# A change to a kernel

A Trainium2 kernel in raw Bass. Each change is traced through the code before it is run; then its result is given, and at the end why.

## The inputs

From the reference program:

~~~python
kernel_name = 'mk_seq_postln_d1_jaxref_r8_d91f28'
~~~

The reference program's inputs, by name, type and shape:

~~~text
L0_attn_x: float32 [8, 512, 256]
L0_attn_w_qkv: float32 [256, 768]
L0_attn_w_out: float32 [256, 256]
L0_ffn_gate_w: float32 [16, 256]
L0_ffn_gate_b: float32 [16]
L0_ffn_w1: float32 [16, 176, 256]
L0_ffn_b1: float32 [16, 176]
L0_ffn_w2: float32 [16, 256, 176]
L0_ffn_b2: float32 [16, 256]
L0_ffn_w3: float32 [16, 176, 256]
L0_ffn_b3: float32 [16, 176]
L0_ffn_ws1: float32 [352, 256]
L0_ffn_bs1: float32 [352]
L0_ffn_ws2: float32 [256, 352]
L0_ffn_bs2: float32 [256]
L0_ffn_ws3: float32 [352, 256]
L0_ffn_bs3: float32 [352]
~~~

## The kernel

This version passes the check below. Parts that the changes do not touch are left out, as marked.

~~~python
from contextlib import ExitStack
import numpy as np
import concourse.bass as bass
from concourse import mybir
P = 128
B, S, D = 8, 512, 256
HEADS, HD = 16, 16
E, H, HS, TOP_K = 16, 176, 352, 6
KD = D // P
QT = S // P
GH = 4
NG = HEADS // GH
# ... lines 13 to 18 left out
T_ALL = B * S
# ... lines 20 to 35 left out
ST = 3
HALF = 2
HT_TOK = HALF * P
HALVES = T_ALL // HT_TOK
HC1 = 10
T1 = ST * HC1
T_SH = ST * HALVES
# ... lines 43 to 63 left out
    (0, 0): "m", (0, 1): "q0", (0, 2): "k0", (0, 3): "v0", (0, 4): "v1", (0, 5): "q1", (0, 6): "k1", (0, 7): "t0",
    (1, 1): "t1", (1, 2): "m", (1, 4): "p0", (1, 5): "p1",
    (2, 1): "m", (2, 4): "x0", (2, 5): "x1",
    (3, 0): "m", (3, 1): "r", (3, 7): "d",
}
REST_AT = {(0, 2): 0, (0, 3): 1, (0, 6): 2, (0, 7): 3}
PARTS_AT = {(0, 3): 0, (0, 4): 1, (0, 7): 2, (1, 0): 3}
SUM_AT = {(1, 4): 0, (1, 6): 1}
STATS_AT = {(1, 5): 0, (1, 6): 1}
INVERSE_AT = (1, 7)
NORMALIZE_AT = {(2, 1): 0, (2, 2): 1}
ROUTE_AT = {(3, 1): 0, (3, 2): 1, (3, 4): 2, (3, 5): 3, (3, 6): 4}
SOFTMAX_AT = (3, 2)
SHIFT_AT = {(0, 3): 0, (0, 5): 1, (1, 3): 0, (1, 4): 1, (2, 2): 0, (2, 3): 1, (3, 1): 0, (3, 3): 1}
SPLIT_X_AT, LOW_X_AT = (3, 1), (3, 3)
ATTEND_AT = {1: 1, 2: 2, 3: 3}
READ_AT, ROWS_AT, RECIP_AT, NORM_AT, ATTEND_FIRST_AT = 3, 5, 5, 6, 7
PE_ORDER = [
    ["FAPMG", "AFGPM", "FPMGA", "AFPMG", "FAPMG", "FPGAM", "AFGMP", "FPGAM"],
    ["FAPMG", "APFMG", "FPMGA", "FGPMA", "FPGMA", "FGAMP", "PFGMA", "FPGAM"],
    ["FAPMG", "PFAMG", "FPMGA", "PAMFG", "FAMPG", "FPGAM", "AFPMG", "FPGAM"],
    ["PAMFG", "APFMG", "FPMGA", "AFPMG", "FAMGP", "FPGAM", "FPAMG", "FPGAM"],
]
MAXIMA_AHEAD = [
    [1, 2, 2, 1, 2, 2, 0, 0],
    [1, 1, 2, 0, 2, 2, 0, 0],
    [1, 2, 2, 1, 1, 2, 0, 2],
    [1, 2, 2, 1, 1, 2, 0, 0],
]
PROBS_AHEAD = [
    [2, 2, 2, 2, 1, 2, 1, 2],
    [2, 2, 2, 2, 1, 2, 1, 2],
    [1, 2, 1, 2, 1, 2, 1, 2],
    [2, 0, 2, 0, 1, 2, 1, 2],
]
NEXT_BATCH = ("q0", "k0", "q1", "k1", "v0", "v1")
QK = NEXT_BATCH[:4]
BATCH_BEFORE = ("t0", "t1", "p0", "p1", "x0", "x1", "r", "d")
K_BY_ACT = 1
PROLOGUE = ["q0", "k0", "q1", "k1", "v0", "v1", "m"]
EPILOGUE = list(BATCH_BEFORE)
WARM_UP, KEEP_WARM = 16, 8
SCATTERS_AT = {(0, 1): 1, (0, 4): 1, (0, 6): 1}
SCATTERS_AT.update({(1, s): 1 for s in (2, 3, 4, 5)})
SCATTERS_AT.update({(2, s): 1 for s in (0, 1, 2, 3, 6, 7)})
SCATTERS_AT.update({(3, s): 2 if s in (2, 4, 6) else 1 for s in range(SUBS)})
SCATTERS_LAST = {(0, s): 1 for s in (1, 2, 3, 4, 5, 6)}
SCATTERS_LAST.update({(1, s): 1 for s in (0, 2, 3, 4, 5)})
SCATTERS_LAST.update({(2, s): 1 for s in (0, 1, 2, 3, 6, 7)})
SCATTERS_LAST.update({(3, 0): 1, (3, 1): 1, (3, 2): 2, (3, 3): 1, (3, 4): 2})
RANK_AT = (0, 0)
SPLIT_BIAS_AT = {(1 + n // 4, 2 * (n % 4)): n for n in range(8)}
ROWS_TILE = 1
FIRST_W_AT = {(0, 4): 0, (1, 0): 1, (1, 4): 2, (2, 0): 3, (2, 6): 4, (3, 2): 5}
EPILOGUE_AT = {2: ("t0", "t1"), 4: ("p0", "p1"), 6: ("x0", "x1"), 8: ("r",), 10: ("d",)}
NORMALIZE_TILE, SOFTMAX_TILE, STORE_X1_TILE, RANK_TILE = 5, 9, 8, 10
SCATTERS_UP_TO_INVERSE = 9
TABLE_TILES = (11, 12, 14)
PADS_FROM = 14
SCATTERS_FROM = 12
W_ITEMS = ST + E
W_ORDER = (0, 1, 14, 2, 3, 4, 5, 6, 7, 8, 9, 10, 11, 12, 13, 15)
W_ITEM_AT = {2: 6, 4: 7, 6: 8, 9: 9, 12: 10, 14: 11, 16: 12, 18: 13, 20: 14}
W_LOAD_AT = {13: 12, 15: 13, 17: 14}
W_FRONT, W_ON_SP = max(W_ITEM_AT.values()) + 1, min(W_LOAD_AT.values())
LATE_W = W_ITEMS - W_FRONT
LATE_TURNS, END_TURNS = 2, 1
LATE_W_AT = {6 * m + 4 + half: (m, half) for m in range(LATE_W) for half in range(2)}
LATE_LOAD_AT = {6 * m: m for m in range(LATE_W)}
LATE_CHECK = 4
ON_PE = UNROLL * LATE_TURNS
BIAS_LOADS = 4
BIAS_LOAD_AT = {4 * n + 2: n for n in range(BIAS_LOADS)}
END_LOADS = BLOCKS - LAST_BLOCKS - END_TURNS * UNROLL
END_LOAD_AT = {END_LOADS + n: n for n in range(ST + 1)}
END_SPLIT_AT = {END_LOADS + 7 + 2 * i: i for i in range(ST)}
assert END_LOADS >= 4 * (T_ALL // P)
assert all((e - (E - TOP_K)) * T_ALL >= P * (UNROLL * LATE_TURNS + LATE_CHECK) for e in W_ORDER[W_FRONT - ST:])
AFTER_SCORES, AFTER_ATTEND, AFTER_ROUTER, AFTER_RANK, AFTER_TABLES, AFTER_SCATTER = 2, 5, 9, 12, 13, 15
FINAL_ORDER = (10, 0, 1, 11, 2, 3, 12, 4, 5, 13, 6, 7, 14, 8, 9, 15)
# ... lines 144 to 150 stand in the diff
def fills_of(g, s):
    done = sum(FILLS_OF_SUB[g][:s])
    return tuple(range(done, done + FILLS_OF_SUB[g][s]))
def key_of(stage, g=None):
    return [k for k in MISC if MISC[k] == stage and g in (None, k[0])][0]
def has(b, g, stage):
    first, last = isinstance(b, int) and b == 0, isinstance(b, int) and b == B - 1
    if first and stage in BATCH_BEFORE:
        return False
    return not (last and (stage in NEXT_BATCH or (stage == "m" and g == NG - 1)))
MISC_FIRST = [k for k in MISC if has(0, k[0], MISC[k])]
def fill_of(n, b=1):
    return n % 2, (b - 1) * (len(MISC) // 2) + (n + 1) // 2
def fill_no(b, key):
    if isinstance(b, int) and b == 0:
        return fill_of(len(PROLOGUE) + MISC_FIRST.index(key) + 1)
    keys = list(MISC)
    if isinstance(b, int) and b == B - 1:
        keys = [k for k in keys if has(b, k[0], MISC[k])]
    return fill_of(len(PROLOGUE) + len(MISC_FIRST) + keys.index(key) + 1, b)
FILLS_BEFORE_EPILOGUE = (
    len(PROLOGUE) + len(MISC_FIRST) + (B - 2) * len(MISC) + len([k for k in MISC if has(B - 1, k[0], MISC[k])])
)
assert len(MISC) % 2 == 0
def epilogue_fill(stage):
    return fill_of(FILLS_BEFORE_EPILOGUE + EPILOGUE.index(stage) + 1)
def postln_layer(nc, xT, x, wqk, wv, wo, gw, gb, ws, we, be, b13, b2s, out):
    fp32, f32r, bf16 = mybir.dt.float32, mybir.dt.float32r, mybir.dt.bfloat16
    i32, u32 = mybir.dt.int32, mybir.dt.uint32
    ALU, ACT, AX = mybir.AluOpType, mybir.ActivationFunctionType, mybir.AxisListType
    ctx = ExitStack()
    phase_a = ExitStack()
    phase_b, phase_w, phase_z, phase_l, phase_s = ExitStack(), ExitStack(), ExitStack(), ExitStack(), ExitStack()
    def sem(name):
        return ctx.enter_context(nc.semaphore(name))
    def sb(name, shape, dt=fp32, where=ctx):
        return where.enter_context(nc.sbuf_tensor(name, shape, dt))
    def sa(name, shape, dt=fp32):
        return sb(name, shape, dt, phase_a)
    with ctx:
        x1_d = nc.dram_tensor("x1_d", (T_ALL + P, D), fp32).ap()
        z_d = nc.dram_tensor("z_d", (T_ALL + P, D), fp32).ap()
        x1T_d = nc.dram_tensor("x1T_d", (B, P, KD, S), fp32).ap()
        xs_d = nc.dram_tensor("xs_d", (E * CAP + P, PAY), fp32).ap()
        pads_d = nc.dram_tensor("pads_d", (P, PAY), fp32).ap()
        ident = sb("ident", [P, P])
        half_neg = sb("half_neg", [P, 2 * QT])
        stats = sb("stats", [P, QT, 6])
        mean_var = sb("mean_var", [P, QT, 2])
        var_eps = sb("var_eps", [P, QT])
        rstd = sb("rstd", [P, QT])
        bias = sb("bias13", [P, 2, ST])
        b2_rows = sb("b2_rows", [P, D])
        bias_parts = sb("bias_parts", [BIAS_ROWS, UP], bf16)
        one_expert = sb("one_expert", [BIAS_ROWS, E], bf16)
        scan_ones = sb("scan_ones", [P, E])
        expert_no = sb("expert_no", [P, E])
        tables = sb("tables", [1, 4, P], i32)
        block_e = sb("block_e", [P, 2 * P])
        pick = sb("pick", [P, 4, E])
        combine = sb("combine", [P, UNROLL])
        tokens = sb("tokens", [P, UNROLL], u32)
        stack_q, stack_k = [None, None], [None, None]
        stack_q[0] = sa("stack_q0", [P, HEADS, S], bf16)
        stack_k[0] = sa("stack_k0", [P, HEADS, S], bf16)
        parts = [[sa(f"{n}_{p}", [P, 2, S], bf16) for p in ("h", "m", "l")] for n in ("q", "k")]
        rest = sa("rest", [P, 2, S])
        xT_raw = sa("xT_raw", [P, KD, S])
        XT = [sa(f"xT_{n}", [P, KD, S], f32r) for n in ("hi", "lo")]
        WQK = [sa(f"wqk_{n}", [P, KD, 4, P], f32r) for n in ("hi", "lo")]
        WV = [sa(f"wv_{n}", [P, KD, D], f32r) for n in ("hi", "lo")]
        stack_q[1] = sa("stack_q1", [P, HEADS, S], bf16)
        stack_k[1] = sa("stack_k1", [P, HEADS, S], bf16)
        probs = [sa(f"probs{kt}", [P, GH, S - P * kt]) for kt in range(QT)]
        values = [sa(f"values{n}", [P, QT, HEADS, 32]) for n in range(2)]
        ident_bf = sa("ident_bf", [P, P], bf16)
        causal = sa("causal", [P, P], bf16)
        shift = sa("shift", [E, P])
        shift_rest = sa("shift_rest", [E, P])
        shift_parts = [[sa(f"shift_{p}{n}", [E, P], bf16) for p in ("h", "m", "l")] for n in range(2)]
# ... lines 231 to 252 left out
        before = sa("before", [P, P], bf16)
# ... lines 254 to 288 left out
        hidden = [sb(f"hidden{n}", [P, HT_TOK]) for n in range(2)]
        h_hi = [sb(f"h_hi{n}", [P, HT_TOK], f32r) for n in range(2)]
        h_lo = [sb(f"h_lo{n}", [P, HT_TOK], f32r) for n in range(2)]
# ... lines 292 to 308 left out
        x1T_late = [sb(f"x1T_late{n}", [P, KD, HT_TOK]) for n in range(HALVES - HC1 - 1)]
        fin_x = [sb(f"fin_x{n}", [P, HALF, D]) for n in range(HALVES)]
        fin_z = [sb(f"fin_z{n}", [P, HALF, D]) for n in range(HALVES)]
        fin_stats = sb("fin_stats", [P, HALVES, HALF, 6])
        fin_mv = sb("fin_mv", [P, HALVES, HALF, 2])
        fin_var = sb("fin_var", [P, HALVES, HALF])
        fin_rstd = sb("fin_rstd", [P, HALVES, HALF])
        fin_shift = sb("fin_shift", [P, HALVES, HALF])
# ... lines 317 to 394 left out
        h_hi_done = sem("h_hi_done")
        h_lo_done = sem("h_lo_done")
# ... lines 397 to 422 left out
        fin_loaded = [sem(f"fin_loaded{n}") for n in range(HALVES)]
# ... lines 424 to 447 left out
        def weights_at(T):
            return W if T < T1 else W_END
# ... lines 450 to 454 left out
        def split_x1_of(T):
            return T // ST + 1 if T % ST == 1 and T // ST + 1 < HALVES else None
# ... lines 457 to 481 left out
        def bank_of(T):
            return (T + (T >= T1)) % 2
# ... lines 484 to 486 left out
        def _(sp):
# ... lines 488 to 643 left out
            for hc in range(HC1 + 2, HALVES):
# ... lines 645 to 652 left out
            for k in range(HALVES):
                store_final(k)
            sp.wait_ge(out_stored, 16 * HALVES)
        @block.tensor
        def _(pe):
# ... lines 658 to 844 left out
            def shared_up(T):
                t, hc, n = T % ST, T // ST, bank_of(T)
                if T < ST:
                    pe.wait_ge(wt_lo, t + 1)
                if T1 <= T < T1 + ST:
# ... lines 850 to 852 left out
                if T in (T1, T1 + 1):
                    pe.wait_ge(hb_done, BLOCKS - 1 + T - T1)
# ... lines 855 to 862 left out
            def shared_down(T):
                t, hc, n = T % ST, T // ST, bank_of(T)
                pe.wait_ge(h_lo_done, T + 1)
# ... lines 866 to 869 left out
                for j in range(HALF):
                    for m, (a, b) in enumerate(PARTS3):
                        last = nc.tensor.matmul(
                            y_ps[sum_of(hc)][:, j * D:j * D + D], (h_hi, h_lo)[a][n][:, j * P:j * P + P],
# ... lines 874 to 968 left out
            for T in range(T1):
# ... lines 970 to 975 left out
            shared_down(T1 - 2)
            shared_down(T1 - 1)
# ... lines 978 to 988 left out
            shared_up(T1)
            block_hT(end, k, False)
            block_down(end, k - 1, earlier[0], False)
            shared_up(T1 + 1)
            block_down(end, k, earlier[1], False)
            for T in range(T1 + 2, T_SH):
                shared_up(T)
                shared_down(T - 2)
            shared_down(T_SH - 2)
            shared_down(T_SH - 1)
        @block.scalar
        def _(act):
# ... lines 1001 to 1139 left out
            def silu(T):
                n = bank_of(T)
                act.wait_ge(uv_tile_full, T + 1)
                if T >= 2:
                    act.wait_ge(h_lo_done, T - 1)
                nc.scalar.activation(hidden[n][:], uv_ps[n][:, 0:HT_TOK], ACT.Silu,
                                     bias=bias[:, 0, T % ST:T % ST + 1]).then_inc(gated_done, 1)
            def high(T):
# ... lines 1148 to 1150 left out
                copy(h_hi[bank_of(T)][:], hidden[bank_of(T)][:]).then_inc(h_hi_done, 1)
# ... lines 1152 to 1182 left out
            def load_late_w(m):
                if m == 0:
                    act.wait_ge(down_done, T1)
# ... lines 1186 to 1272 left out
            for T in range(T1):
# ... lines 1274 to 1293 left out
            high(T1 - 1)
# ... lines 1295 to 1305 left out
            silu(T1)
            high_h(end, k, False)
            weigh(end, k - 1, adds, False)
            silu(T1 + 1)
            high(T1)
            split_x1(HC1 + 1)
            weigh(end, k, adds, False)
            for T in range(T1 + 2, T_SH):
# ... lines 1314 to 1317 left out
                if T >= FINAL_FROM + NORMALIZED_BEHIND:
                    normalized(T - FINAL_FROM - NORMALIZED_BEHIND)
            high(T_SH - 1)
            for m in range(T_SH - FINAL_FROM - NORMALIZED_BEHIND, HALVES):
                normalized(m)
        @block.vector
        def _(dve):
            def split_w(i):
                dve.wait_ge(wt_hi, i + 1)
                if i < ST:
                    nc.vector.tensor_tensor(W[1][:, i],
                                            w_raw[i % 2][:, 0:6 * P].rearrange("p (s n) -> p s n", s=6),
                                            W[0][:, i].bitcast(fp32), ALU.subtract).then_inc(wt_lo, 1)
                else:
                    e = W_ORDER[i - ST]
                    nc.vector.tensor_tensor(w_all[:, e, 1, :], w_raw[i % 2][:], w_all[:, e, 0, :].bitcast(fp32),
                                            ALU.subtract).then_inc(wt_lo, 1)
            def low_x1(hc):
# ... lines 1336 to 1338 left out
                low = in_order(src, x1T_at(hc)[:, 1], hc)[1]
                nc.vector.tensor_tensor(low, raw, high, ALU.subtract).then_inc(x1T_lo_done, 1)
# ... lines 1341 to 1356 left out
            def normalize(buf, done, tiles=range(QT)):
                for qt in tiles:
                    last = nc.vector.tensor_scalar(buf[:, qt, 0:D], buf[:, qt, 0:D], mean_var[:, qt, 0:1],
                                                   rstd[:, qt:qt + 1], ALU.subtract, ALU.mult)
# ... lines 1361 to 1379 left out
            def rest_of(nb, tile, no):
                dve.wait_ge(misc_free[no[0]], no[1])
                nc.vector.tensor_tensor(rest[:, tile % 2, :], rest[:, tile % 2, :],
                                        parts[tile % 2][0][:, tile // 2, :], ALU.subtract).then_inc(rest_done, 1)
            def low_x_of(nb):
                dve.wait_ge(xT_hi_done, nb + 1)
                nc.vector.tensor_tensor(XT[1][:], xT_raw[:], XT[0][:].bitcast(fp32), ALU.subtract).then_inc(
                    xT_lo_done, 1)
            def split_shift(G, gpar, no, step):
                high, mid, low = shift_parts[gpar]
                if step == 0:
                    dve.wait_ge(misc_free[no[0]], no[1])
                    nc.vector.tensor_tensor(shift_rest[:], shift[:], high[:], ALU.subtract).then_inc(shift_step, 1)
# ... lines 1393 to 1395 left out
                else:
                    dve.wait_ge(shift_step, 3 * G + 2)
                    nc.vector.tensor_tensor(low[:], shift_rest[:], mid[:], ALU.subtract).then_inc(shift_step, 1)
# ... lines 1399 to 1409 left out
            def route(t, tp, no, part):
# ... lines 1411 to 1418 left out
                elif part == 1:
# ... lines 1420 to 1422 left out
                    nc.vector.tensor_tensor(logits[:], logits[:], top[:].unsqueeze(2).to_broadcast([P, QT, E]),
                                            ALU.subtract).then_inc(router_step, 1)
# ... lines 1425 to 1456 left out
            def rank(t, tp, no):
# ... lines 1458 to 1472 left out
                nc.vector.tensor_scalar(index[tp][:].rearrange("p (q k) -> p q k", q=QT), top_place[:, :, 0:TOP_K],
                                        1.0, None, ALU.subtract).then_inc(index_done, 1)
            def expert_rows(no):
                dve.wait_ge(misc_free[no[0]], no[1])
                nc.vector.tensor_scalar(pad_rows[:], carry[0:1, :], 1.0, None, ALU.subtract).then_inc(pad_rows_done, 1)
# ... lines 1478 to 1590 left out
            for n, ((hi, lo), raw, names) in enumerate(
# ... lines 1592 to 1594 left out
                nc.vector.tensor_tensor(lo[:].rearrange(names), raw, hi[:].bitcast(fp32).rearrange(names),
                                        ALU.subtract).then_inc(w_lo_done, 1)
                if n == 0:
                    dve.wait_ge(xT_hi_done, 1)
                    nc.vector.tensor_tensor(XT[1][:], xT_raw[:], XT[0][:].bitcast(fp32), ALU.subtract).then_inc(
                        xT_lo_done, 1)
            dve.wait_ge(w_hi_done, 4)
            nc.vector.tensor_tensor(GW[:, :, E:2 * E], gw_raw[:], GW[:, :, 0:E].bitcast(fp32),
                                    ALU.subtract).then_inc(w_lo_done, 1)
# ... lines 1604 to 1618 left out
            def hide(T):
                n = bank_of(T)
                dve.wait_ge(gated_done, T + 1)
                nc.vector.scalar_tensor_tensor(hidden[n][:], uv_ps[n][:, HT_TOK:2 * HT_TOK],
                                               bias[:, 1, T % ST:T % ST + 1], hidden[n][:], ALU.add,
                                               ALU.mult).then_inc(hidden_done, 1)
            def low(T):
                dve.wait_ge(h_hi_done, T + 1)
                n = bank_of(T)
                nc.vector.tensor_tensor(h_lo[n][:], hidden[n][:], h_hi[n][:].bitcast(fp32),
                                        ALU.subtract).then_inc(h_lo_done, 1)
# ... lines 1630 to 1635 left out
            def low_x(j0, k, early):
                dve.wait_ge(x_hi_done, j0 + (k + 1))
                nc.vector.tensor_tensor(xb_lo[k % 2][:], xt_ps[k % 2][:, 0:D].rearrange("p (d t) -> p d t", d=KD),
                                        xb_hi[k % 2][:].bitcast(fp32), ALU.subtract).then_inc(x_lo_done, 1)
            def low_h(j0, k):
                dve.wait_ge(hb_hi_done, j0 + (k + 1))
                nc.vector.tensor_tensor(hb_lo[k % 2][:], ht_ps[k % 2][:, 0:P], hb_hi[k % 2][:, 0, :].bitcast(fp32),
                                        ALU.subtract)
                nc.vector.tensor_tensor(hb_hi[k % 2][PACK:PACK + HR, 1, :], ht_ps[k % 2][0:HR, P:2 * P],
                                        hb_hi[k % 2][0:HR, 1, :].bitcast(fp32), ALU.subtract).then_inc(hb_lo_done, 1)
# ... lines 1646 to 1655 left out
            def low_end_w(i):
                dve.wait_ge(end_hi, i + 1)
                nc.vector.tensor_tensor(W_END[1][:, i], end_raw[:, i].rearrange("p (s n) -> p s n", s=6),
                                        W_END[0][:, i].bitcast(fp32), ALU.subtract).then_inc(end_lo, 1)
            def split_late_w(m, half):
                e = W_ORDER[W_FRONT - ST + m]
                cols = slice(W2_AT * half, W_COLS if half else W2_AT)
                dve.wait_ge(late_w_hi, 2 * m + half + 1)
                nc.vector.tensor_tensor(w_all[:, e, 1, cols], late_raw[:, cols], w_all[:, e, 0, cols].bitcast(fp32),
                                        ALU.subtract).then_inc(late_w_lo, 1)
            def blocks(j0, first, last):
                for k in range(blocks_of(last)):
                    block_hide(j0, k)
                    if not (first and k < 1):
                        low_h(*moved(j0, k - 1))
                    if not (last and k >= LAST_BLOCKS - 2):
                        low_x(*moved(j0, k + 2), first)
                        weights_of(*moved(j0, k + 2))
                    if isinstance(j0, int) and j0 + k in LATE_W_AT:
                        split_late_w(*LATE_W_AT[j0 + k])
                    if isinstance(j0, int) and j0 + k in END_SPLIT_AT:
                        low_end_w(END_SPLIT_AT[j0 + k])
            def final_stats(m):
                i = FINAL_ORDER[m]
                dve.wait_ge(fin_sum, m + 1)
                if i >= HC1:
                    dve.wait_ge(down_done, ST * (i + 1))
                    nc.vector.tensor_tensor(fin_x[i][:], y_ps[sum_of(i)].rearrange("p (q d) -> p q d", q=HALF), fin_x[i][:],
                                            ALU.add).then_inc(z_done, 1)
                    dve.wait_ge(z_done, i + 1)
                for q in range(HALF):
                    last = nc.vector.bn_stats(fin_stats[:, m, q, :], fin_x[i][:, q, :])
                last.then_inc(fin_stats_done, 1)
                dve.wait_ge(fin_stats_done, m + 1)
                settle(dve, passed_dve)
                for q in range(HALF):
                    last = nc.vector.bn_aggr(fin_mv[:, m, q, :], fin_stats[:, m, q, :])
                last.then_inc(fin_mv_done, 1)
                for first, end in FINAL_GROUPS:
                    if m == end - 1:
                        units = slice(first, end)
                        dve.wait_ge(fin_mv_done, m + 1)
                        nc.vector.tensor_scalar(fin_var[:, units, :], fin_mv[:, units, :, 1], EPS, None,
                                                ALU.add).then_inc(fin_var_done, 1)
            def final_shift(k):
                units = slice(*FINAL_GROUPS[k])
                dve.wait_ge(fin_rstd_done, k + 1)
                nc.vector.scalar_tensor_tensor(fin_shift[:, units, :], fin_mv[:, units, :, 0], -1.0,
                                               fin_rstd[:, units, :], ALU.mult, ALU.mult).then_inc(fin_shift_done, 1)
            def low_t(stage):
                no, k = epilogue_fill(stage), int(stage[1])
                dve.wait_ge(misc_free[no[0]], no[1])
                nc.vector.tensor_tensor(t_lo[:, k, :], t_raw[:, k, :], t_hi[:, k, :].bitcast(fp32),
                                        ALU.subtract).then_inc(t_lo_done, 1)
            for T in range(T1):
                for stage in EPILOGUE_AT.get(T - 1, ()):
                    if stage[0] in "tx":
                        low_t(stage)
                hide(T)
                if T >= 1:
                    low(T - 1)
                if split_x1_of(T) is not None:
                    low_x1(split_x1_of(T))
                if T in W_ITEM_AT:
                    split_w(W_ITEM_AT[T])
                if T >= 5 and (T - 5) % ST == 0:
                    shared_out((T - 5) // ST)
                epilogue(T)
            low(T1 - 1)
            shared_out(HC1 - 1)
            for k in range(2):
                low_x(0, k, True)
                weights_of(0, k)
            by_blocks(dve, blocks)
            end, k = BLOCKS - LAST_BLOCKS, LAST_BLOCKS - 1
            hide(T1)
            low_h(end, k)
            hide(T1 + 1)
            low(T1)
            low_x1(HC1 + 1)
            for T in range(T1 + 2, FINAL_FROM + HALVES):
                if T < T_SH:
                    hide(T)
                if T - 1 < DVE_LOW_UP_TO:
                    low(T - 1)
                if T < T_SH and split_x1_of(T) is not None:
                    low_x1(split_x1_of(T))
                m = T - FINAL_FROM
                for k, (_, end) in enumerate(FINAL_GROUPS):
                    if m == end + 1:
                        final_shift(k)
                if m >= 0:
                    final_stats(m)
            final_shift(len(FINAL_GROUPS) - 1)
        @block.gpsimd
        def _(pool):
            def mask(G, kt):
                pool.wait_ge(exp_done, SF * G + (4, 8, 10, 12)[kt])
                settle(pool, passed_pool)
                diag = probs[kt][:, :, 0:P]
                nc.gpsimd.affine_select(out=diag, in_=diag, pattern=[[0, GH], [1, P]], compare_op=ALU.is_ge,
                                        fill=0.0, base=0, channel_multiplier=-1).then_inc(mask_done, 1)
            def split_x(nb):
                pool.wait_ge(xT_hi_done, nb + 1)
                nc.gpsimd.tensor_tensor(XT[1][:], xT_raw[:], XT[0][:].bitcast(fp32), ALU.subtract).then_inc(
                    xT_lo_done, 1)
            def misc_stage(b, g, stage, no):
                t = b - 1
                if stage[0] in "tx":
                    k = int(stage[1])
                    pool.wait_ge(misc_free[no[0]], no[1])
                    nc.gpsimd.tensor_tensor(t_lo[:, k, :], t_raw[:, k, :], t_hi[:, k, :].bitcast(fp32),
                                            ALU.subtract).then_inc(t_lo_done, 1)
            def last_part(nb, tile):
                part, half = parts[tile % 2], tile // 2
                pool.wait_ge(part_m_done, 4 * nb + (tile + 1))
                nc.gpsimd.tensor_tensor(part[2][:, half, :], rest[:, tile % 2, :], part[1][:, half, :],
                                        ALU.subtract).then_inc(part_l_done, 1)
            def inverse_std(ready, step, c):
                tiles = slice(0, QT)
                pool.wait_ge(ready, 4 * c + 4)
                settle(pool, passed_pool)
                nc.gpsimd.tensor_scalar(var_eps[:, tiles], mean_var[:, tiles, 1], EPS, None, ALU.add).then_inc(
                    step, 1)
                pool.wait_ge(step, 2 * c + 1)
                nc.gpsimd.tensor_tensor(rstd[:, tiles], var_eps[:, tiles], half_neg[:, tiles], ALU.pow).then_inc(
                    step, 1)
            def iteration(b, par):
                whole = isinstance(b, int)
                for g in range(NG):
                    G = 4 * b + g
                    for s in range(SUBS):
                        if (g, s) == INVERSE_AT and not (whole and b == 0):
                            inverse_std(ln_step, rstd_step, b - 1)
                        if s % 2:
                            mask(G, s // 2)
                        stage = MISC.get((g, s))
                        if stage and has(b, g, stage):
                            misc_stage(b, g, stage, fill_no(b, (g, s)))
                        if (g, s) in PARTS_AT and not (whole and b == LAST):
                            last_part(b + 1, PARTS_AT[g, s])
                        if b == 1 and (g, s) in SPLIT_BIAS_AT:
                            split_bias(SPLIT_BIAS_AT[g, s], 4 * G + s // 2)
                            pool.wait_ge(bias_step, SPLIT_BIAS_AT[g, s] + 1)
                        scatters = SCATTERS_LAST if b == LAST else SCATTERS_AT
                        if (g, s) in scatters and not (whole and b < 2):
                            done = sum(scatters[k] for k in scatters if k < (g, s))
                            for n in range(done, done + scatters[g, s]):
                                scatter(b - 2, par, n)
            def split_bias(step, masks):
                raw, rest_rows = bias_raw[0:BIAS_ROWS, 0:UP], bias_rest[0:BIAS_ROWS, 0:UP]
                if step > 0:
                    pool.wait_ge(bias_step, step)
                pool.wait_ge(mask_done, masks)
                if step == 0:
                    pool.wait_ge(bias_loaded, 48)
                    nc.gpsimd.tensor_copy(bias_parts[:], raw).then_inc(bias_step, 1)
                elif step == 1:
                    nc.gpsimd.tensor_tensor(rest_rows, raw, bias_parts[:], ALU.subtract).then_inc(bias_step, 1)
                elif step == 2:
                    nc.gpsimd.tensor_copy(bias_parts[32:64, :], bias_rest[32:64, 0:UP]).then_inc(bias_step, 1)
                elif step == 3:
                    nc.gpsimd.tensor_copy(bias_parts[64:96, :], bias_rest[64:96, 0:UP]).then_inc(bias_step, 1)
                elif step == 4:
                    nc.gpsimd.tensor_tensor(bias_raw[64:96, 0:UP], bias_rest[64:96, 0:UP], bias_parts[64:96, :],
                                            ALU.subtract).then_inc(bias_step, 1)
                elif step == 5:
                    nc.gpsimd.tensor_copy(bias_parts[64:96, :], bias_raw[64:96, 0:UP]).then_inc(bias_step, 1)
                elif step == 6:
                    nc.gpsimd.tensor_tensor(one_expert[:], ident_bf[0:BIAS_ROWS, 0:E], ident_bf[0:BIAS_ROWS, 32:32 + E],
                                            ALU.add).then_inc(bias_step, 1)
                else:
                    nc.gpsimd.tensor_tensor(one_expert[:], one_expert[:], ident_bf[0:BIAS_ROWS, 64:64 + E],
                                            ALU.add).then_inc(bias_step, 1)
            def scatter(t, tp, n):
                if n == 0:
                    pool.wait_ge(index_done, t + 1)
                    settle(pool, passed_pool)
                nc.gpsimd.indirect_dma_start(
                    out=xs_d[:, :], out_offset=bass.IndirectOffsetOnAxis(ap=index[tp][:, n:n + 1], axis=0),
                    in_=x1p[tp][:, n // TOP_K, :], in_offset=None).then_inc(scattered[tp], 16)
            nc.gpsimd.memset(ident[:], 0.0).then_inc(cleared, 1)
            nc.gpsimd.memset(ident_bf[:], 0.0).then_inc(cleared, 1)
            nc.gpsimd.memset(causal[:], 0.0).then_inc(cleared, 1)
            nc.gpsimd.memset(half_neg[:], -0.5)
            for n in range(2):
                nc.gpsimd.memset(values[n][:, :, :, HD:32], 0.0).then_inc(cleared, 1)
            nc.gpsimd.memset(before[:], 1.0).then_inc(cleared, 1)
            nc.gpsimd.memset(pad_block[:], 0.0).then_inc(cleared, 1)
            nc.gpsimd.memset(bias_raw[:], 0.0).then_inc(cleared, 1)
            for n in range(2):
                nc.gpsimd.memset(x1p[n][:, :, ID_COL:PAY], 0.0).then_inc(cleared, 1)
            pool.wait_ge(cleared, CLEARED)
            for m in (ident, ident_bf):
                nc.gpsimd.affine_select(out=m[:], in_=m[:], pattern=[[-1, P]], compare_op=ALU.not_equal, fill=1.0,
                                        base=0, channel_multiplier=1).then_inc(consts, 1)
            nc.gpsimd.affine_select(out=causal[:], in_=causal[:], pattern=[[-1, P]], compare_op=ALU.is_ge,
                                    fill=MASKED, base=0, channel_multiplier=1).then_inc(consts, 1)
            for n in range(2):
                nc.gpsimd.memset(values[n][:, :, :, HD:HD + 1], 1.0).then_inc(consts, 1)
            nc.gpsimd.affine_select(out=before[:], in_=before[:], pattern=[[1, P]], compare_op=ALU.is_gt, fill=0.0,
                                    base=0, channel_multiplier=-1).then_inc(consts, 1)
            nc.gpsimd.iota(pad_block[:, ID_COL:ID_COL + 1].bitcast(i32), pattern=[[1, 1]], base=T_ALL,
                           channel_multiplier=1).then_inc(consts, 1)
            for n in range(2):
                nc.gpsimd.iota(x1p[n][:, :, ID_COL:ID_COL + 1].bitcast(i32), pattern=[[P, QT]], base=n * S,
                               channel_multiplier=1).then_inc(consts, 1)
            nc.gpsimd.iota(carry[:], pattern=[[CAP, E]], base=1, channel_multiplier=0,
                           allow_small_or_imprecise_dtypes=True).then_inc(consts, 1)
            nc.gpsimd.iota(step[:], pattern=[[CAP, E], [P, T_ALL // P]], base=1, channel_multiplier=0,
                           allow_small_or_imprecise_dtypes=True).then_inc(consts, 1)
            nc.gpsimd.iota(block_no[:], pattern=[[P, 2]], base=0, channel_multiplier=1,
                           allow_small_or_imprecise_dtypes=True).then_inc(consts, 1)
            nc.gpsimd.iota(expert_no[:], pattern=[[1, E]], base=0, channel_multiplier=0,
                           allow_small_or_imprecise_dtypes=True).then_inc(consts, 1)
            for tile in range(4):
                last_part(0, tile)
            split_x(1)
            for b in range(B):
                iteration(b, b % 2)
            def low(T):
                pool.wait_ge(h_hi_done, T + 1)
                n = bank_of(T)
                nc.gpsimd.tensor_tensor(h_lo[n][:], hidden[n][:], h_hi[n][:].bitcast(fp32),
                                        ALU.subtract).then_inc(h_lo_done, 1)
            def bias_rows():
                pool.wait_ge(wt_lo, W_FRONT)
                for n in range(2):
                    pool.wait_ge(scattered[n], 16 * SCATTERS * (B // 2))
                for n in range(2):
                    nc.gpsimd.memset(hb[n][:, H:H + 1], 1.0).then_inc(hb_ones, 1)
                    nc.gpsimd.memset(hb[n][:, H + 1:HB], 0.0).then_inc(hb_ones, 1)
            def add_rows(j0, k, adds, early):
                pool.wait_ge(y_out, j0 + (k + 1))
                if not (early and k < SUMS):
                    pool.wait_ge(added[k % SUMS], adds + 16 * (k // SUMS))
                elif k == 0:
                    pool.wait_ge(x1_stored, STORED * (B + 1))
                    pool.wait_ge(z_set, 32)
                elif k == 1:
                    for n in range(2):
                        pool.wait_ge(z_stored[n], 16 * (HC1 // 2))
                settle(pool, passed_pool)
                nc.gpsimd.indirect_dma_start(
                    out=(x1_d, z_d)[k % SUMS][:, :], out_offset=bass.IndirectOffsetOnAxis(ap=tokens[:, k:k + 1], axis=0),
                    in_=y_sb[k % 4][:], in_offset=None, compute_op=ALU.add).then_inc(added[k % SUMS], 16)
            def blocks(j0, adds, first, last):
                for k in range(blocks_of(last)):
                    add_rows(j0, k, adds, first)
            def final_sum(m):
                i = FINAL_ORDER[m]
                pool.wait_ge(fin_loaded[i], 32)
                nc.gpsimd.tensor_tensor(fin_x[i][:], fin_x[i][:], fin_z[i][:], ALU.add).then_inc(fin_sum, 1)
            for n in range(SCATTERS):
                if n == SCATTERS_UP_TO_INVERSE:
                    inverse_std(ln_step, rstd_step, LAST)
                if 5 * n >= 12:
                    pool.wait_ge(uv_tile_full, 5 * n // 12)
                scatter(LAST - 1, 1 - LAST % 2, n)
            for n in range(SCATTERS):
                pool.wait_ge(uv_tile_full, SCATTERS_FROM + 2 * n // 3)
                scatter(LAST, LAST % 2, n)
            bias_rows()
            adds_by_turns(pool, blocks)
            def final_inverse(k):
                first, end = FINAL_GROUPS[k]
                units = slice(first, end)
                pool.wait_ge(fin_var_done, k + 1)
                nc.gpsimd.tensor_tensor(fin_rstd[:, units, :], fin_var[:, units, :],
                                        half_neg[:, 0:HALF * (end - first)].rearrange("p (m q) -> p m q", q=HALF),
                                        ALU.pow).then_inc(fin_rstd_done, 1)
            for T in range(DVE_LOW_UP_TO, FINAL_FROM + HALVES):
                m = T - FINAL_FROM
                if T < T_SH:
                    low(T)
                if m == 0:
                    final_sum(0)
                    final_sum(1)
                for k, (_, end) in enumerate(FINAL_GROUPS):
                    if m == end:
                        final_inverse(k)
                if m + 2 < HALVES:
                    final_sum(m + 2)
            final_inverse(len(FINAL_GROUPS) - 1)
def laid_out(i):
    f = {k: np.asarray(v) for k, v in i.items()}
    x = f["L0_attn_x"]
    wqkv = f["L0_attn_w_qkv"].reshape(KD, P, 3, 2, HEADS // 2, HD)
    wqk = wqkv[:, :, 0:2].transpose(1, 0, 3, 2, 5, 4).reshape(P, KD * 4 * P)
    wv = f["L0_attn_w_qkv"].reshape(KD, P, 3, D)[:, :, 2].transpose(1, 0, 2).reshape(P, KD * D)
    ws = np.zeros((ST, P, 6, P), np.float32)
    b13 = np.zeros((P, 2, ST), np.float32)
    padded = np.zeros((ST * P, D), np.float32)
    for n, (w, bias) in enumerate((("L0_ffn_ws1", "L0_ffn_bs1"), ("L0_ffn_ws3", "L0_ffn_bs3"))):
        padded[0:HS] = f[w]
        ws[:, :, 2 * n:2 * n + 2, :] = padded.reshape(ST, P, KD, P).transpose(0, 3, 2, 1)
        column = np.zeros(ST * P, np.float32)
        column[0:HS] = f[bias]
        b13[:, n, :] = column.reshape(ST, P).T
    padded[0:HS] = f["L0_ffn_ws2"].T
    ws[:, :, 4:6, :] = padded.reshape(ST, P, KD, P)
    we = np.zeros((E, P, W_COLS), np.float32)
    for n, name in enumerate(("L0_ffn_w1", "L0_ffn_w3")):
        w = f[name].transpose(0, 2, 1).reshape(E, KD, P, H)
        for k in range(KD):
            we[:, :, k * UP + n * H:k * UP + n * H + H] = w[:, k]
    w2 = f["L0_ffn_w2"].transpose(0, 2, 1)
    we[:, :, W2_AT:W2_AT + D] = w2[:, 0:P]
    for row in (0, PACK):
        we[:, row:row + HR, W2_AT + D:W_COLS] = w2[:, P:H]
    we[:, HR, W2_AT + D:W_COLS] = f["L0_ffn_b2"]
    return {
        "xT": np.concatenate([x, x[:1]]).reshape(B + 1, S, KD, P).transpose(0, 3, 2, 1),
        "x": x.reshape(B, QT, P, D).transpose(0, 2, 1, 3),
        "wqk": wqk,
        "wv": wv,
        "wo": f["L0_attn_w_out"].reshape(KD, P, D).transpose(1, 0, 2).reshape(P, KD * D),
        "gw": f["L0_ffn_gate_w"].T.reshape(KD, P, E).transpose(1, 0, 2),
        "gb": np.broadcast_to(f["L0_ffn_gate_b"], (P, E)),
        "ws": ws,
        "we": we,
        "be": np.concatenate([f["L0_ffn_b1"], f["L0_ffn_b3"]], axis=1),
        "b13": b13,
        "b2s": np.broadcast_to(f["L0_ffn_bs2"], (P, D)),
    }
def kernel(**inputs):
    import concourse.bacc as bacc
    from concourse.bass_utils import run_bass_kernel_spmd as run
    nc = bacc.Bacc("TRN2", target_bir_lowering=False, num_devices=1)
    arrays, args = {}, {}
    for name, a in laid_out(inputs).items():
        a = np.ascontiguousarray(a)
        arrays[f"in_{name}"] = a
        args[name] = nc.dram_tensor(f"in_{name}", a.shape, mybir.dt.from_np(a.dtype), kind="ExternalInput").ap()
    args["out"] = nc.dram_tensor("out_0", (T_ALL, D), mybir.dt.float32, kind="ExternalOutput").ap()
    postln_layer(nc, **args)
    got = run(nc, [arrays], core_ids=[0]).results[0]["out_0"]
    return np.ascontiguousarray(got).reshape(B, S, D)
~~~

## The check

Each version is built for the chip and then run in the instruction-level simulator with its race detector on. The run must end, and the outputs must be finite and agree with the reference within bounds. A version can fail by a data race, a semaphore race, a deadlock, NaN or inf, wrong values, a read of memory that it has not written, or a refusal by the build. The simulator fills memory that was never written with NaN and refuses most reads of bytes that still belong to an earlier tile.

## Change 1, to the kernel above

~~~diff
--- before.py
+++ after.py
@@ -144,7 +144,7 @@
 FINAL_FIRST = 2
 FINAL_GROUPS = ((0, 4), (4, 8), (8, 12), (12, 14), (14, 16))
 NORMALIZED_BEHIND = 6
-FINAL_FROM = DVE_LOW_UP_TO = T1 + 6
+FINAL_FROM, DVE_LOW_UP_TO = T1 + 6, T_SH
 SPLIT_FIRST_X1_AT = (3, 4)
 CLEARED, CONSTS = 11, 14
 GAP, GAP2 = 352, 3160
~~~

### Trace

1. The diff has one hunk. `FINAL_FROM = DVE_LOW_UP_TO = T1 + 6` becomes `FINAL_FROM, DVE_LOW_UP_TO = T1 + 6, T_SH`. No buffer, bank or shape is declared anew. The printed users of `DVE_LOW_UP_TO` are the VectorE tail loop, where it bounds `low`, and the GpSimd tail loop, where it is the start of `range(DVE_LOW_UP_TO, FINAL_FROM + HALVES)`. Touched through them are `h_lo`, `fin_x`, `fin_rstd` and the semaphores `h_lo_done`, `fin_sum`, `fin_rstd_done`.

2. Numbers. `T_ALL = B * S` = 4096, `HT_TOK` = 256, so `HALVES` = 16, which matches the 16 entries of `FINAL_ORDER`. `T1 = ST * HC1` = 30 and `T_SH` = 48. `FINAL_FROM` stays 36, while `DVE_LOW_UP_TO` goes from 36 to 48. `FINAL_FROM + HALVES` = 52.

3. Is every `low(T)` still issued exactly once? VectorE issues `low(T1)` = low(30) before its loop. The loop runs T = 32 to 51 with `if T - 1 < DVE_LOW_UP_TO: low(T - 1)`. The first trip gives low(31), a middle trip T = 40 gives low(39), and T = 48 gives low(47). T = 49 fails the test 48 < 48. On GpSimd `if T < T_SH: low(T)` is false at T = 48, its first trip. So lows 30 to 47 each have one issuer, all on VectorE, and `h_lo_done` would count to 48 as written. The operands are SBUF `hidden`, `h_hi`, `h_lo`, and VectorE already runs the same instruction for smaller T, so legality closes.

4. What else lived in the GpSimd loop? Before, T ran 36 to 51, so `m = T - FINAL_FROM` ran 0 to 15. Now T runs 48 to 51 and m takes only 12, 13, 14, 15. The body has `if m == 0:` followed by `final_sum(0)` and `final_sum(1)`. That condition is never true now.

5. The remaining sums: `if m + 2 < HALVES: final_sum(m + 2)` gives final_sum(14) at m = 12 and final_sum(15) at m = 13, and nothing at 14 or 15. So `fin_sum`, incremented by one in `final_sum`, could reach 2 at most instead of 16. The old trips m = 0 to 11 issued sums 0 to 13; they are gone.

6. Inverses: `if m == end: final_inverse(k)` with `FINAL_GROUPS` ends 4, 8, 12, 14, 16. m = 12 issues k = 2 and m = 14 issues k = 3; the call after the loop issues k = 4. The inverses for k = 0 and 1 are dropped as well.

7. Who waits on `fin_sum`? VectorE at T = 36 does hide(36), low(35), then `final_stats(0)`, whose first line is `dve.wait_ge(fin_sum, m + 1)`, so at least 1. VectorE's queue is strict FIFO per the Trainium skill's PSUM page, and a wait sits in that one stream, so hide(37) and everything after it stays behind this wait.

8. Does GpSimd supply that 1? Its first trip is T = 48, m = 12. The order in the body is: low skipped, `m == 0` false, then `final_inverse(2)`, which starts with `pool.wait_ge(fin_var_done, k + 1)`, at least 3. Only after that comes final_sum(14). `fin_var_done` is incremented inside `final_stats` when `m == end - 1`, so the third increment needs m = 11 on VectorE. VectorE stands at m = 0. GpSimd waits for VectorE and VectorE waits for GpSimd: a closed cycle.

9. Would it clear if the inverse came later? Even with sums 14 and 15 issued, `fin_sum` stops at 2 and `final_stats(2)` wants 3, so the shortage alone also stops the run. No other printed line increments `fin_sum`.

10. Is any race met earlier? Up to T = 36 VectorE issues what it issued before: low(35) was already there, and low(36) is placed at T = 37, behind the blocked wait. GpSimd merely issues fewer instructions. TensorE then stops at `pe.wait_ge(h_lo_done, T + 1)` for T = 36. The left-out lines around 1314 and 1630 are not printed and cannot add sums on GpSimd's printed loop.

11. Weighing: the moved lows themselves look sound, but the loop bound also carried the final sums. The cycle between `fin_sum >= 1` and `fin_var_done >= 3` holds on every schedule, and no certain fault precedes it. The forecast is a deadlock.

Verdict before the run: it deadlocks (chance of passing: 2 in 100).

### Result

The version deadlocked.

~~~text
DeadlockException: Deadlock detected!
simulate(): machine quiescent with 11 timeline(s) still parked — deadlock:
  Core 0: DVE waits for PL, PL waits for DVE.
  The program has branches, so an instruction said to be still to come may never run.
  Core 0: DVE is stuck at I-16467 (EventSemaphore, just before kernel.py:1683): fin_sum (Sem225) is 0 and must be >= 1. PL I-18281 (TensorTensor, kernel.py:1908) would add 1, but comes 1 instruction after I-18279, where PL is stuck; 1 more instruction would add to it.
  Core 0: PL is stuck at I-18279 (TensorTensor, kernel.py:1924): fin_var_done (Sem228) is 0 and must be >= 3. DVE I-16515 (TensorScalarPtr, kernel.py:1698) would add 1, but comes 31 instructions after I-16467, where DVE is stuck; 4 more instructions would add to it.
  Core 0: ACT is stuck at I-13830 (Activation, kernel.py:1145): h_lo_done (Sem177) is 36 and must be >= 37. DVE I-16479 (TensorTensor, kernel.py:1628) would add 1, but comes 8 instructions after I-16467, where DVE is stuck; 11 more instructions 
~~~

## Trying a fix

Step 8 found it: DVE waits for fin_sum (0) >= 1 while PL waits for fin_var_done (0) >= 3. GpSimd's range must start at FINAL_FROM again, restoring all sums and inverses, with its low guarded by DVE_LOW_UP_TO so that VectorE keeps the moved work.

~~~diff
--- before.py
+++ after.py
@@ -1925,7 +1925,7 @@
                                         half_neg[:, 0:HALF * (end - first)].rearrange("p (m q) -> p m q", q=HALF),
                                         ALU.pow).then_inc(fin_rstd_done, 1)
-            for T in range(DVE_LOW_UP_TO, FINAL_FROM + HALVES):
+            for T in range(FINAL_FROM, FINAL_FROM + HALVES):
                 m = T - FINAL_FROM
-                if T < T_SH:
+                if DVE_LOW_UP_TO <= T < T_SH:
                     low(T)
                 if m == 0:
~~~

GpSimd again runs m = 0 to 15, so 16 sums and five inverses are issued; final_inverse(0) at m = 4 needs only final_stats(3). VectorE alone issues lows 30 to 47. Its new risk is waiting in final_stats before a low it owes: at m = 3 it wants down_done 36, but low(38) is already issued, and m = 15 follows low(47). The left-out waits are the remaining, small risk. Chance of passing: 93 in 100.

The patched version passed the check.

The run confirms that the patched version ends and passes the race detector; it was not run on a chip. The patch cures the fault: it brings back the dropped sums and inverses with their own waits, and adds no wait that the kernel before the change did not have on GpSimd. VectorE keeps lows 30 to 47, so the patch takes back nothing of what the change set out to move. With `DVE_LOW_UP_TO` equal to `T_SH`, the new guard never holds, and GpSimd's `low` stays defined but uncalled.

## Why change 1 failed

The rule comes from the code: each engine's stream passes its waits in order, so two engines hang when each waits for an increment that stands later in the other's stream. Before the change both names were 36, so `m` started at 0 and `final_sum(0)` came ahead of any `final_inverse`.

A chip would hang too (not run): the Trainium skill on debugging hangs names unsatisfiable semaphore waits as a cause.

The trace in hindsight. The forecast was right, and step 8 decided it. Step 7's "first line" is inexact: `i = FINAL_ORDER[m]` stands before the wait, which is the first instruction. The message confirms the two remaining `fin_sum` increments of step 5 and `h_lo_done` at 36. Step 10's stop of TensorE at T = 36 is likely but not named in the printed message, and lines of that engine are left out. Step 9's shortage is real but never reached. The patched version, with lows 30 to 47 on VectorE, bears out step 3 for the simulator.

To carry over. When a constant that moves work between engines also bounds a loop, check every other statement in that loop, here those keyed on `m`, and recount the semaphore increments they supply.
